# A change to a kernel

A Trainium2 kernel in raw Bass for eight cores. Each change is traced through the code before it is run; then its result is given, and at the end why.

## The inputs

From the reference program:

~~~python
kernel_name = 'mk_decoder_preln_d1_seqx_r8_2d7449'
~~~

The reference program's inputs, by name, type and shape, before any split over the cores:

~~~text
x: float32 [2, 256, 512]
ctx_4096: float32 [2, 512, 512]
L0_attn_norm_w: float32 [512]
L0_attn_in_proj_w: float32 [18560, 512]
L0_attn_conv_w: float32 [10240, 4]
L0_attn_conv_b: float32 [10240]
L0_attn_dt_bias: float32 [128]
L0_attn_A_log: float32 [128]
L0_attn_Dp: float32 [128]
L0_attn_gnorm_w: float32 [8192]
L0_attn_out_proj_w: float32 [512, 8192]
L0_xattn_x1_scale: float32 [1]
L0_xattn_x1_zp: float32 [1]
L0_xattn_x2_scale: float32 [1]
L0_xattn_x2_zp: float32 [1]
L0_ffn_W_up: float32 [512, 512]
L0_ffn_gate_w: float32 [4, 512]
L0_ffn_expert_bias: float32 [4]
L0_ffn_lora_A: float32 [4, 8, 512]
L0_ffn_lora_B: float32 [4, 512, 8]
~~~

## The kernel

This version passes the check below. Parts that the changes do not touch are left out, as marked.

~~~python
from contextlib import ExitStack
import numpy as np
import concourse.bass as bass
from concourse import mybir
P = 128
D_MODEL = 512
HALF = D_MODEL // 2
KT = D_MODEL // P
SEQS, SEQ = 2, 256
CORES = 8
OWN = SEQS * SEQ // CORES
WIN = SEQ
HIST = WIN - OWN
GROUPS = 8
LAST = GROUPS - 1
WARM_UP = 44
FIRST_WARM_UP = 46
SECOND_WARM_UP = 8
GCH = 1024
PAIRS = GCH // P
BLOCK = GCH // 2
HB = 8
HD = 64
DUO = 4 * HD
DUOS = PAIRS // 2
SLOTS = 1 + DUOS
TILES = 1 + PAIRS
WRING = 5
HRAW = 6
QRAW = 5
TAPS = 4
CONVS = 2 + PAIRS
EPS = 1e-5
EXPERTS, RANK = 4, 8
LORA = EXPERTS * RANK
NZ = LORA + EXPERTS
ROUND = float(2 ** 23)
MID = 128.0
MINUS = -1e30
ATANH = (0.33333208142790355, 0.2001076362138231, 0.1400090260932672, 0.14005993539252168)
# ... lines 41 to 43 left out
ACT = mybir.ActivationFunctionType
ALU = mybir.AluOpType
AX_X = mybir.AxisListType.X
def past(eng, s, count):
    if count > 0:
        eng.wait_ge(s, count)
class Steps:
    def __init__(self, sem, names):
        self.sem, self.names, self.made = sem, list(names), 0
    def did(self, ins, name):
        assert self.names[self.made] == name, (self.names[self.made], name)
        self.made += 1
        ins.then_inc(self.sem, 1)
    def until(self, name):
        return self.sem, self.names.index(name) + 1
def decoder_program(nc, x_win, dead_in, w_hid, w_bc, w_gate, w_dt, small_tab, d_tab, gn_tab, w_out, ctx_in, w_up, w_z, lora_b, acs_rows, out):
    with ExitStack() as stack:
        def sem(name):
            return stack.enter_context(nc.semaphore(name))
        top = [(nc.sbuf_base + 63) // 64 * 64]
        def put(name, shape, dt=F32, at=top):
            size = int(np.prod(shape[1:])) * (2 if dt == BF16 else 4)
            t = nc.alloc_sbuf_tensor_at(name, shape, dt, offset=at[0])
            at[0] += (size + 31) // 32 * 32
            return t
# ... lines 69 to 116 left out
        acc = put("acc", [OWN, D_MODEL], at=early)
        n_t = put("n_t", [OWN, D_MODEL], at=early)
        col = put("col", [OWN, D_MODEL], at=early)
# ... lines 120 to 148 left out
        lvl2 = put("lvl2", [P, KT, D_MODEL], BF16)
        wz = put("wz", [P, KT, NZ])
        lb = put("lb", [LORA + 1, D_MODEL])
        up_sum = put("up_sum", [P, D_MODEL])
        z_sum = put("z_sum", [P, NZ])
        ones_bf = put("ones_bf", [P, OWN], BF16)
        inv = put("inv", [P, 3])
        shift = put("shift", [P, 2])
        s12 = put("s12", [P, 4])
        unround = put("unround", [P, 1])
        lvl1_t = put("lvl1_t", [P, KT, OWN], BF16)
        rsum = put("rsum", [OWN, 1])
        stat2 = put("stat2", [OWN, 2, 6])
        mv2 = put("mv2", [OWN, 2, 2])
        var2 = put("var2", [OWN, 2])
        rstd2 = put("rstd2", [OWN, 2])
        aff = put("aff", [OWN, 3])
        n_tt = put("n_tt", [P, KT, OWN])
        logits = put("logits", [OWN, EXPERTS])
        lmax = put("lmax", [OWN, 1])
        hit = put("hit", [OWN, EXPERTS])
        turn = put("turn", [OWN, EXPERTS])
        zm = put("zm", [OWN, LORA + 1])
        zm_t = put("zm_t", [LORA + 1, OWN])
        acc_w = put("acc_w", [P, HALF])
        rstd_w = put("rstd_w", [P, 1])
        res = put("res", [P, HALF])
        assert top[0] <= nc.sbuf_usable_end, (top[0], nc.sbuf_usable_end)
        def bank(name):
            return stack.enter_context(nc.psum_tensor(name, [P, 512], F32))
        ps_p = [bank("ps_p0"), bank("ps_p1")]
        ps_t = [bank("ps_t0"), bank("ps_t1")]
        ps_g, ps_s, ps_d, ps_o = bank("ps_g"), bank("ps_s"), bank("ps_d"), bank("ps_o")
# ... lines 182 to 244 left out
        out_added = sem("out_added")
        scales = Steps(sem("scales"), ("turn0", "turn1", "turn2", "turn3", "unround", "ones",
                                       "inv0", "inv1", "ninv0", "shift0", "shift1", "s", "s_shift1", "s_shift2", "s_both"))
        ctx_scaled = sem("ctx_scaled")
        ctx_rounded = sem("ctx_rounded")
        lvl2_made = sem("lvl2_made")
        pe_tail = Steps(sem("pe_tail"), ("col", "joined", "w_sums", "up_sums", "lvl1_turned0", "lvl1_turned1", "row", "x", "acc_turned", "acc_spread",
                                         "z", "rstd_spread", "zm_turned", "ffn"))
        act_tail = Steps(sem("act_tail"), ("acc", "affine0", "affine1", "lvl1_kept0", "lvl1_kept1", "nt_kept", "acc_w",
                                           "up_sums"))
        pool_sums = Steps(sem("pool_sums"), ("up1", "z1", "up2", "z2", "up3", "z3"))
        pool_tail = Steps(sem("pool_tail"), ("rstd0", "acc_col", "rstd1"))
        vec_tail = Steps(sem("vec_tail"), (
            "col", "stats0", "aggr0", "var0", "naff", "aff0", "aff1", "lvl10", "lvl11", "wz", "rsum", "acc_row", "acc",
            "stats1", "aggr1", "var1", "nmean", "logits", "lmax", "hit", "first", "zm", "rstd_w", "zm_t", "res"))
        def has(g):
            return 0 <= g < GROUPS
        def slot(g, d):
            return SLOTS * g + 1 + d
        def slots(body, start=0):
            for g in range(start, GROUPS + 2):
                for i in range(SLOTS):
                    body(g, i, SLOTS * g + i)
        def tiles_of(k):
            g, i = divmod(k, SLOTS)
            if not has(g):
                return ()
            return (TILES * g,) if i == 0 else (TILES * g + 2 * i - 1, TILES * g + 2 * i)
        def raw_of(n):
            g, t = divmod(n, TILES)
            if t == 0:
                return bc_raw[:, g % 2, 0, :], bc_in[g % 2], 16 * (g // 2 + 1)
            m = DUOS * g + (t - 1) // 2
            return hid_raw[:, m % HRAW, (t - 1) % 2, :], hid_in[m % HRAW], 16 * (m // HRAW + 1)
        def turn_bank(g, at):
            return ps_t[at % 2]
        DUO3, BC, DUO0, DUO1, YT, DUO2 = range(6)
        block = stack.enter_context(nc.Block())
        @block.sync
        def _(sp):
            def load_bc(g):
                past(sp, proj_made, slot(g - 2, -1) + 1)
                sp.dma_start(bc_raw[:, g % 2], w_bc[g]).then_inc(bc_in[g % 2], 16)
            def load_hid(g, d):
                m = DUOS * g + d
                before, part = divmod(m - HRAW, DUOS)
                past(sp, w_lo_made, TILES * before + 1 + 2 * (part + 1))
                sp.dma_start(hid_raw[:, m % HRAW], w_hid[m]).then_inc(hid_in[m % HRAW], 16)
            def load_gate(g):
                first = KT * g + QRAW - KT
                gate_blocks(first, min(first + KT, KT * GROUPS))
            def gate_blocks(first, end):
                for n in range(first, end):
                    past(sp, gate_projected, n - QRAW + 1)
                    sp.dma_start(gate_raw[:, n % QRAW], w_gate[n]).then_inc(gate_in[n % QRAW], 16)
            def load_wo(g):
                first = 4 * g + QRAW - 4
                wo_blocks(first, min(first + 4, 4 * GROUPS))
            def wo_blocks(first, end):
                for n in range(first, end):
                    past(sp, out_made, n - QRAW + 1)
                    sp.dma_start(wo_raw[:, n % QRAW], w_out[n]).then_inc(wo_in[n % QRAW], 16)
            def load_rows(g):
                past(sp, diff_made, g - 1)
                for b in range(2):
                    src = acs_rows[2 * g + b:2 * g + b + 1].to_broadcast([OWN, HB, OWN])
                    sp.dma_start(rows[b * OWN:(b + 1) * OWN, g % 2], src).then_inc(rows_in[g % 2], 16)
# ... lines 312 to 340 left out
            for g in range(1, GROUPS + 1):
# ... lines 342 to 357 left out
                if g == 4:
                    for dst, src in ((wup[:], w_up), (wz[:], w_z), (lb[0:LORA], lora_b)):
                        sp.dma_start(dst, src).then_inc(ffn_in, 16)
            sp.wait_ge(*vec_tail.until("res"))
            sp.dma_start(out[:, 0:HALF], res[0:OWN]).then_inc(stored, 16)
            sp.wait_ge(stored, 32)
        @block.gpsimd
        def _(pool):
# ... lines 366 to 373 left out
            pool_pre.did(nc.gpsimd.memset(osum[:], 0.0), "zero_osum")
            pool.wait_ge(*pool_pre.until("zero_osum"))
            for ap, name in ((ident, "ident"), (ident_bf, "ident_bf")):
                pool_pre.did(nc.gpsimd.affine_select(out=ap[:], in_=ap[:], compare_op=ALU.not_equal, fill=1.0, base=0,
                                                     pattern=[[-1, P]], channel_multiplier=1), name)
            for n, base in enumerate((0, OWN, -OWN)):
                pool_pre.did(nc.gpsimd.affine_select(out=pair[:], in_=pair[:], compare_op=ALU.not_equal, fill=1.0,
                                                     base=base, pattern=[[-1, P]], channel_multiplier=1), f"pair{n}")
                pool.wait_ge(*pool_pre.until(f"pair{n}"))
            pool_pre.did(nc.gpsimd.affine_select(out=upper[:], in_=upper[:], compare_op=ALU.is_ge, fill=0.0, base=0,
                                                 pattern=[[1, P]], channel_multiplier=-1), "upper")
            pool.wait_ge(*pool_pre.until("upper"))
            for b in range(2):
                own = slice(b * OWN, (b + 1) * OWN)
                pool_pre.did(nc.gpsimd.tensor_copy(causal[own, :], upper[own, own]), f"causal{b}")
                pool.wait_ge(*pool_pre.until(f"causal{b}"))
            for b in range(2):
                pool.wait_ge(*vec_pre.until(f"ms{b}"))
                pool_pre.did(nc.gpsimd.tensor_tensor(rms[:, b:b + 1], ms_e[:, b:b + 1], half_f[:, 0:1], ALU.pow),
                             f"scale{b}")
            pool.wait_ge(*vec_pre.until("var"))
            pool_pre.did(nc.gpsimd.tensor_tensor(rstd_t[:], var_e[:], half_f[:, 0:1], ALU.pow), "rstd")
            def low_parts(k):
                for n in tiles_of(k):
                    pool.wait_ge(w_hi_made, n + 1)
                    nc.gpsimd.tensor_tensor(w_lo[:, n % WRING, :], raw_of(n)[0], w_hi[:, n % WRING, :].bitcast(F32),
                                            ALU.subtract).then_inc(w_lo_made, 1)
            def own_differences(g):
                if g:
                    pool.wait_ge(rows_in[g % 2], 32 * ((g + 1) // 2))
                    pool.wait_ge(cb_mixed, g)
                    nc.gpsimd.tensor_tensor(dec[:], rows[:, g % 2],
                                            acs_col[:, g, :].unsqueeze(2).to_broadcast([P, HB, OWN]), ALU.subtract
                                            ).then_inc(diff_made, 1)
                if g == 0:
                    pool.wait_ge(late_tabs_in, 16 * 3)
                past(pool, mix_made, g)
                nc.gpsimd.tensor_tensor(skip[:], pair[:, 0:OWN].unsqueeze(1).to_broadcast([P, HB, OWN]),
                                        d_all[:, g, :].unsqueeze(2).to_broadcast([P, HB, OWN]), ALU.mult
                                        ).then_inc(skip_made, 1)
            def steps_mixed(g):
                pool.wait_ge(cb_mixed, g + 1)
                nc.gpsimd.tensor_tensor(mix[:], mix[:], dt_col[:, g, :].unsqueeze(2).to_broadcast([P, HB, OWN]),
                                        ALU.mult).then_inc(dt_mixed, 1)
            def skip_mixed(g):
                pool.wait_ge(dt_mixed, g + 1)
                pool.wait_ge(skip_made, g + 1)
                nc.gpsimd.tensor_tensor(mix[:], mix[:], skip[:], ALU.add).then_inc(mix_made, 1)
            def group_norm(g):
                pool.wait_ge(ss_kept, g + 1)
                past(pool, out_added, g)
                nc.gpsimd.tensor_tensor(rstd_g[:], ss_g[:], half_f[:, 0:1], ALU.pow).then_inc(rstd_made, 1)
            def weight_sums(k):
                if k == 1:
                    pool.wait_ge(ffn_in, 48)
                else:
                    pool.wait_ge(*pool_sums.until(f"z{k - 1}"))
                for name, to, w in (("up", up_sum, wup), ("z", z_sum, wz)):
                    so_far = w[:, 0, :] if k == 1 else to[:]
                    pool_sums.did(nc.gpsimd.tensor_tensor(to[:], so_far, w[:, k, :], ALU.add), f"{name}{k}")
            def residual():
                pool.wait_ge(w_lo_made, 5)
                pool.wait_ge(*vec_pre.until("ln1"))
                pool_pre.did(nc.gpsimd.tensor_tensor(osum[OWN:P, :], xt[OWN:P, 1, :], ln[OWN:P, 1, :], ALU.add),
                             "residual")
                pool.wait_ge(*pool_pre.until("residual"))
            low_parts(0)
            low_parts(1)
            def step(g, i, k):
                if i == 0 and has(g - 1):
                    steps_mixed(g - 1)
                    skip_mixed(g - 1)
                low_parts(k + 2)
                if k == 0:
                    residual()
                if i == 0:
                    if has(g - 2):
                        group_norm(g - 2)
                if i == (2 if g else 3) and has(g):
                    own_differences(g)
                if g == LAST - 1 and i > 1:
                    weight_sums(i - 1)
            slots(step)
            pool.wait_ge(rstd_made, GROUPS)
            for n in range(2):
                pool.wait_ge(*vec_tail.until(f"var{n}"))
                pool_tail.did(nc.gpsimd.tensor_tensor(rstd2[:, n:n + 1], var2[:, n:n + 1], half_f[0:OWN, 0:1], ALU.pow),
                              f"rstd{n}")
                if n == 0:
                    pool.wait_ge(*vec_tail.until("col"))
                    pool.wait_ge(*act_tail.until("acc"))
                    pool_tail.did(nc.gpsimd.tensor_tensor(acc[:], acc[:], col[:], ALU.add), "acc_col")
        @block.scalar
        def _(act):
            act.dma_start(xt[:, 1], x_win[P:2 * P]).then_inc(x_in[1], 16)
            act.dma_start(small[:], small_tab).then_inc(small_in, 16)
            act.dma_start(dead_row[:], dead_in).then_inc(dead_row_in, 16)
            act.wait_ge(*pool_pre.until("half"))
            act_pre.did(nc.scalar.activation(warm[:], half_f[:], ACT.Exp), "warm")
            def high_part(n):
                raw, loaded, count = raw_of(n)
                act.wait_ge(loaded, count)
                if n >= WRING:
                    g, t = divmod(n - WRING, TILES)
                    act.wait_ge(proj_made, slot(g, -1 if t == 0 else (t - 1) // 2) + 1)
                nc.scalar.activation(w_hi[:, n % WRING, :], raw, ACT.Copy).then_inc(w_hi_made, 1)
            def high_parts(k):
                for n in tiles_of(k):
                    high_part(n)
# ... lines 483 to 507 left out
            def tanh_conv(i, k):
                act.wait_ge(conved, 6 * (k + 1))
                n = WIN + OWN if i == 0 else 2 * WIN
                nc.scalar.activation(ps_p[k % 2][:, 0:n], cacc[:, k % 2, 0:n], ACT.Tanh).then_inc(conv_tanh, 1)
            def keep_cb_old(g):
                act.wait_ge(cb_made, g + 1)
                past(act, yold_made, g)
                nc.scalar.copy(cb_old[:].rearrange("j t i -> j (t i)"), ps_t[BC % 2][:, 0:2 * OWN]
                               ).then_inc(cb_old_made, 1)
            def decay(g):
                act.wait_ge(diff_made, g + 1)
                nc.scalar.activation(dec[:], dec[:], ACT.Relu, scale=-1.0).then_inc(fall_made, 1)
                act.wait_ge(fall_made, g + 1)
                nc.scalar.activation(dec[:], dec[:], ACT.Exp, scale=-1.0).then_inc(decay_made, 1)
            def tanh_gate(g):
                act.wait_ge(gate_projected, KT * (g + 1))
                past(act, gate_made, g)
                nc.scalar.activation(thg[:], ps_g[:], ACT.Tanh, scale=0.5).then_inc(gate_tanh, 1)
            def squares(g):
                for j in range(2 if g == LAST else 1):
                    act.wait_ge(yg_made, g + 1 + j)
                    past(act, ss_summed, g)
                    c = slice(j * DUO, (j + 1) * DUO) if g == LAST else slice(0, BLOCK)
                    nc.scalar.activation(ysq[:, c], yg[:, c], ACT.Square, accum_out=ssq[:, j:j + 1]
                                         ).then_inc(ssq_made, 1)
            def context_scaled(k):
                if k == 0:
                    act.wait_ge(*scales.until("s_both"))
                    act.wait_ge(ctx_loaded, 16)
                nc.scalar.activation(ctx_raw[:, k], ctx_raw[:, k], ACT.Relu, scale=inv[:, 1:2], bias=cst[:, 3:4]
                                     ).then_inc(ctx_scaled, 1)
            def context_levels(k):
                act.wait_ge(ctx_rounded, k + 1)
                nc.scalar.activation(lvl2[:, k], ctx_raw[:, k], ACT.Identity, bias=unround[:, 0:1]
                                     ).then_inc(lvl2_made, 1)
# ... lines 543 to 559 left out
            def step_falls():
                act.wait_ge(*vec_pre.until("dt"))
                act.wait_ge(*act_pre.until("neg_a"))
                act_pre.did(nc.scalar.activation(ac_h[:], dt_h[:], ACT.Copy, scale=neg_a[:, 0:1]), "ac")
                act_pre.did(nc.scalar.activation(colsrc[:, 1], dt_h[:, HIST:WIN].unsqueeze(1).to_broadcast([P, 2, OWN]),
                                                 ACT.Copy), "dt_twice")
            def old_factors():
                act.wait_ge(*pe_pre.until("tables"))
                turned_f = [ps_s[:, j * P:(j + 1) * P].rearrange("t (g d h) -> t g d h", d=DUOS, h=4) for j in range(3)]
                act_pre.did(nc.scalar.copy(f_tab[:, :, :, 0, :], turned_f[0]), "tab_f0")
                for b in range(2):
                    duos = slice(2 * b, 2 * b + 2)
                    act_pre.did(nc.scalar.copy(f_tab[:, :, duos, 1, :], turned_f[1 + b][:, :, duos, :]), f"tab_f{b + 1}")
# ... lines 573 to 588 left out
            def step(g, i, k):
                if k == 0:
                    step_sizes()
                if has(g):
                    tap(g, i, k)
                if k == 0:
                    step_squares()
                    high_parts(2)
                if k:
                    high_parts(k + 2)
                if k == SLOTS - 1:
                    decay(0)
                if k == 2:
                    factors()
                if k == 3:
                    old_factors()
                    own_columns()
                if i == 2 and has(g):
                    keep_cb_old(g)
                if i == 3 and 2 <= g <= KT + 1:
                    context_scaled(g - 2)
                if i == 3 and has(g - 1):
                    squares(g - 1)
                if i == 4 and 2 <= g <= KT + 1:
                    context_levels(g - 2)
                if has(g):
                    tanh_conv(i, k)
                if i == 3 and 0 < g < LAST:
                    tanh_gate(g)
                if i == 3 and has(g) and g:
                    decay(g)
                if i == 3 and g == LAST:
                    tanh_gate(g)
                if k == SLOTS:
                    tanh_gate(0)
                if k == 1:
                    step_falls()
            slots(step)
            act.wait_ge(*vec_tail.until("stats0"))
            act_tail.did(nc.scalar.copy(acc[:], ps_p[0][0:OWN, :]), "acc")
            act.wait_ge(*vec_tail.until("aff1"))
            for j in range(2):
                c = slice(j * HALF, (j + 1) * HALF)
                act_tail.did(nc.scalar.activation(n_t[:, c], ps_p[0][0:OWN, c], ACT.Relu, scale=aff[:, 0:1],
                                                  bias=aff[:, 1:2]), f"affine{j}")
            for j in range(2):
                act.wait_ge(*pe_tail.until(f"lvl1_turned{j}"))
                act_tail.did(nc.scalar.activation(lvl1_t[:, 2 * j:2 * j + 2].rearrange("d k t -> d (k t)"),
                                                  ps_t[j][:, 0:2 * OWN], ACT.Identity, bias=unround[:, 0:1]),
                             f"lvl1_kept{j}")
            act.wait_ge(*pe_tail.until("acc_turned"))
            act_tail.did(nc.scalar.copy(n_tt[:].rearrange("d k t -> d (k t)"), ps_t[0][:, 0:KT * OWN]), "nt_kept")
            act.wait_ge(*pe_tail.until("acc_spread"))
            act_tail.did(nc.scalar.copy(acc_w[:], ps_p[1][:, 0:HALF]), "acc_w")
            act.wait_ge(*pe_tail.until("up_sums"))
            act_tail.did(nc.scalar.copy(lb[LORA:LORA + 1, :], ps_o[LORA:LORA + 1, :]), "up_sums")
            act.wait_ge(*vec_tail.until("res"))
            act.dma_start(out[:, HALF:D_MODEL], res[OWN:P]).then_inc(stored, 16)
        @block.tensor
        def _(pe):
            def three(dst, hi, lo, k, first, last):
                nc.tensor.matmul(dst, hi, h_hi[:, k, :], start=first, stop=False)
                nc.tensor.matmul(dst, lo, h_hi[:, k, :], start=False, stop=False)
                return nc.tensor.matmul(dst, hi, h_lo[:, k, :], start=False, stop=last)
            def keep_warm(bank, n):
                for _ in range(n):
                    nc.tensor.matmul(bank[:, 0:P], ident_bf[:], ident_bf[:], start=True, stop=True)
# ... lines 656 to 730 left out
            def turn_duo(g, d, at):
                k = slot(g, d)
                pe.wait_ge(silu_made, k + 1)
                if at == DUO3:
                    past(pe, yt_kept, g)
                    past(pe, hcf_made, DUOS * g + 1)
                elif at == DUO0:
                    past(pe, hcf_made, DUOS * g)
                elif at == DUO1:
                    pe.wait_ge(cb_old_made, g + 1)
                    pe.wait_ge(cb_made, g + 1)
                else:
                    pe.wait_ge(hcf_made, DUOS * g + 2)
                for c in range(2):
                    for t in range(2):
                        ins = nc.tensor.transpose(ps_t[at % 2][:, (2 * c + t) * P:(2 * c + t + 1) * P],
                                                  hid[:, k % 2, t, c * P:(c + 1) * P], ident[:])
                ins.then_inc(turned, 1)
            def from_old(g, duos=(0, 1)):
                pe.wait_ge(cb_old_made, g + 1)
                pe.wait_ge(hcf_made, DUOS * g + 2 + duos[-1] + 1)
                past(pe, yold_scaled, g + duos[0])
                if g == 0:
                    pe.wait_ge(*act_pre.until("tab_c5"))
                n = len(duos) * DUO
                at = slice(duos[0] * DUO, duos[0] * DUO + n)
                for t, rows in ((0, (slice(0, P),) * 2), (1, (slice(OWN, P), slice(0, OWN)))):
                    for b, part in enumerate(rows):
                        dst = ps_s[b * OWN:(b + 1) * OWN, at].rearrange("i (d c) -> i d c", c=DUO)
                        ins = nc.tensor.matmul(dst, cb_old[part, t, :],
                                               hcf[part, g % 2, 2 * b + duos[0]:2 * b + duos[-1] + 1, t, :],
                                               start=(t == 0), stop=(t == 1))
                ins.then_inc(yold_made, 1)
            def among_own(g, heads=range(HB)):
                pe.wait_ge(mix_made, g + 1)
                past(pe, ysum_made, g + heads[0] // 4)
                past(pe, ss_kept, g if g == LAST else g - 1)
                for h in heads:
                    for b in range(2):
                        own = slice(b * OWN, (b + 1) * OWN)
                        ins = nc.tensor.matmul(ps_d[own, h * HD:(h + 1) * HD], mix[own, h, :],
                                               hcf[own, g % 2, 2 * b + h // 4, 1, (h % 4) * HD:(h % 4 + 1) * HD],
                                               start=True, stop=True)
                ins.then_inc(ydiag_made, 1)
# ... lines 775 to 784 left out
            def turn_y(g):
                pe.wait_ge(yg_made, g + 1)
                pe.wait_ge(hcf_made, DUOS * (g + 1) + (1 if has(g + 1) else 0))
                for s in range(4):
                    ins = nc.tensor.transpose(ps_t[YT % 2][:, s * P:(s + 1) * P], yg[:, s * P:(s + 1) * P], ident[:])
                ins.then_inc(y_turned, 1)
            def turn_last_y(j):
                pe.wait_ge(yg_made, LAST + 1 + j)
                pe.wait_ge(hcf_made, DUOS * LAST + 3)
                past(pe, yt_kept, LAST + j)
                for s in (2 * j, 2 * j + 1):
                    ins = nc.tensor.transpose(ps_t[1][:, s * P:(s + 1) * P], yg[:, s * P:(s + 1) * P], ident[:])
                ins.then_inc(y_turned, 1)
# ... lines 798 to 805 left out
            def project_out(g, parts=range(4)):
                if g < LAST:
                    past(pe, out_added, g)
                else:
                    pe.wait_ge(gate_made, GROUPS)
                bank = ps_g if g == LAST else ps_o
                for s in parts:
                    n = 4 * g + s
                    pe.wait_ge(yt_kept, g + 1 + (s // 2 if g == LAST else 0))
                    pe.wait_ge(wo_in[n % QRAW], 16 * (n // QRAW + 1))
                    for b in range(2):
                        ins = nc.tensor.matmul(bank[b * OWN:(b + 1) * OWN, :], y_t[:, s, b, :],
                                               wo_raw[:, n % QRAW, b, :], start=(s == 0), stop=(s == 3))
                    ins.then_inc(out_made, 1)
            def column_sums():
                pe.wait_ge(lvl2_made, KT)
                past(pe, silu_made, SLOTS * GROUPS)
                for k in range(KT):
                    ins = nc.tensor.matmul(ps_p[1][0:OWN, :], ones_bf[:], lvl2[:, k, :], start=(k == 0),
                                           stop=(k == KT - 1))
                pe_tail.did(ins, "col")
            def sum_weights():
                pe.wait_ge(*pool_sums.until("z3"))
                pe_tail.did(nc.tensor.matmul(ps_d[:, P:P + NZ], one_row[:, 0:P], z_sum[:], start=True, stop=True),
                            "w_sums")
                pe_tail.did(nc.tensor.matmul(ps_o[0:OWN, :], one_row[:, 0:OWN], up_sum[:], start=True, stop=True),
                            "up_sums")
            def step(g, i, k):
                c = g - 1
                if k == 0:
                    project_steps()
                if has(g):
                    project(g, i, k)
                if i == 0:
                    if has(g - 2) and g - 2 < LAST - 1:
                        sum_squares(g - 2)
                        project_out(g - 2)
                    if c == 0:
                        project_gate(c, range(KT // 2, KT))
                    if has(c):
                        turn_duo(c, 3, DUO3)
                    if c == LAST:
                        turn_last_y(0)
                        from_old(LAST, (1,))
                        among_own(LAST, range(HB // 2, HB))
                        project_out(LAST, range(1))
                        turn_last_y(1)
                        project_out(LAST, range(1, 2))
                        project_out(LAST, range(2, 3))
                        sum_squares(LAST)
                        project_out(LAST, range(3, 4))
                        column_sums()
                if i == 1:
                    if has(c) and c < LAST:
                        from_old(c)
                        among_own(c)
                    if has(g) and g:
                        products_bc(g)
                if k == 1:
                    project_gate(g, range(1))
                if i == 2:
                    if g == 0:
                        project_gate(g, range(1, KT // 2))
                        products_bc(g)
                    elif has(g):
                        turn_duo(g, 0, DUO0)
                if i == 3:
                    if has(g) and g:
                        project_gate(g)
                    if g == 0:
                        turn_duo(g, 0, DUO0)
                        own_rows()
                        turn_tables()
                    if has(g):
                        turn_duo(g, 1, DUO1)
                    if has(c) and c < LAST:
                        turn_y(c)
                if i == 4:
                    if g == LAST:
                        sum_squares(c)
                        project_out(c, range(2))
                    if has(g):
                        turn_duo(g, 2, DUO2)
                    if g == LAST:
                        project_out(c, range(2, 4))
                        from_old(g, (0,))
                        among_own(g, range(HB // 2))
            slots(step)
            pe.wait_ge(out_added, GROUPS)
            pe_tail.did(nc.tensor.matmul(ps_p[0][0:OWN, :], pair[:, 0:OWN], osum[:], start=True, stop=True), "joined")
            sum_weights()
            for j in range(2):
                pe.wait_ge(*vec_tail.until(f"lvl1{j}"))
                for k in (2 * j, 2 * j + 1):
                    ins = nc.tensor.transpose(ps_t[j][:, (k % 2) * OWN:(k % 2 + 1) * OWN], n_t[:, k * P:(k + 1) * P],
                                              ident[0:OWN, 0:OWN])
                pe_tail.did(ins, f"lvl1_turned{j}")
            for j in range(2):
                pe.wait_ge(*act_tail.until(f"lvl1_kept{j}"))
                for k in (2 * j, 2 * j + 1):
                    row = nc.tensor.matmul(ps_s[0:OWN, 0:1], lvl1_t[:, k, :], ones_bf[:, 0:1], start=(k == 0),
                                           stop=(k == KT - 1))
                if j:
                    pe_tail.did(row, "row")
                for k in (2 * j, 2 * j + 1):
                    ins = nc.tensor.matmul(ps_g[0:OWN, :], lvl1_t[:, k, :], lvl2[:, k, :], start=(k == 0),
                                           stop=(k == KT - 1))
            pe_tail.did(ins, "x")
            halves = [(slice(b * OWN, (b + 1) * OWN), slice(b * HALF, (b + 1) * HALF)) for b in range(2)]
            pe.wait_ge(*vec_tail.until("acc"))
            for k in range(KT):
                ins = nc.tensor.transpose(ps_t[0][:, k * OWN:(k + 1) * OWN], acc[:, k * P:(k + 1) * P],
                                          ident[0:OWN, 0:OWN])
            pe_tail.did(ins, "acc_turned")
            for to, c in halves:
                ins = nc.tensor.matmul(ps_p[1][to, 0:HALF], ident[0:OWN, 0:OWN], acc[:, c], start=True, stop=True)
            pe_tail.did(ins, "acc_spread")
            pe.wait_ge(*act_tail.until("nt_kept"))
            for k in range(KT):
                ins = nc.tensor.matmul(ps_d[0:OWN, 0:NZ], n_tt[:, k, :], wz[:, k, :], start=(k == 0),
                                       stop=(k == KT - 1))
            pe_tail.did(ins, "z")
            for k in range(KT):
                if k == KT - 1:
                    pe.wait_ge(*pool_tail.until("rstd1"))
                    pe_tail.did(nc.tensor.matmul(ps_p[0][:, 0:1], pair[0:OWN, :], rstd2[:, 1:2], start=True, stop=True),
                                "rstd_spread")
                    pe.wait_ge(*vec_tail.until("zm"))
                    pe_tail.did(nc.tensor.transpose(ps_t[1][0:LORA + 1, 0:OWN], zm[:], ident[0:OWN, 0:OWN]),
                                "zm_turned")
                for to, c in halves:
                    nc.tensor.matmul(ps_s[to, 0:HALF], n_tt[:, k, :], wup[:, k, c], start=(k == 0), stop=False)
            pe.wait_ge(*vec_tail.until("zm_t"))
            pe.wait_ge(*act_tail.until("up_sums"))
            for to, c in halves:
                ins = nc.tensor.matmul(ps_s[to, 0:HALF], zm_t[:], lb[:, c], start=False, stop=True)
            pe_tail.did(ins, "ffn")
        @block.vector
        def _(dve):
            def after(steps, name):
                dve.wait_ge(*steps.until(name))
# ... lines 947 to 991 left out
            def conv(g, i, k):
                dve.wait_ge(tapped, k + 1)
                src = ps_p[k % 2]
                for j in range(1, TAPS):
                    for t in range(2):
# ... lines 997 to 1005 left out
                        nc.vector.scalar_tensor_tensor(
                            out=dst, in0=seen, scalar=conv_all[:, g, c, TAPS - 1 - j:TAPS - j], in1=dst,
                            op0=ALU.mult, op1=ALU.add).then_inc(conved, 1)
            def silu(k):
                g, i = divmod(k, SLOTS)
# ... lines 1011 to 1028 left out
                ins.then_inc(silu_made, 1)
            def keep_hid(g, d, at):
                dve.wait_ge(turned, slot(g, d) + 1)
                past(dve, ydiag_made, g - 1)
                nc.vector.tensor_tensor(
                    hcf[:, g % 2, d].rearrange("t c (h p) -> t (c h) p", h=4),
                    ps_t[at % 2][:].rearrange("t (s p) -> t s p", s=8),
                    f_tab[:, g, d].rearrange("t c h -> t (c h)").unsqueeze(2).to_broadcast([P, 8, HD]), ALU.mult
                ).then_inc(hcf_made, 1)
            def keep_cb(g):
                dve.wait_ge(turned, slot(g, -1) + 1)
                if g == 0:
                    after(pool_pre, "causal1")
                past(dve, cb_mixed, g)
                nc.vector.tensor_tensor(cb[:], ps_t[BC % 2][:, 2 * P:2 * P + OWN], causal[:], ALU.mult
                                        ).then_inc(cb_made, 1)
            def mix_cb(g):
                dve.wait_ge(decay_made, g + 1)
                dve.wait_ge(cb_made, g + 1)
                past(dve, ydiag_made, g)
                nc.vector.tensor_tensor(mix[:], dec[:], cb[:].unsqueeze(1).to_broadcast([P, HB, OWN]), ALU.mult
                                        ).then_inc(cb_mixed, 1)
            def outputs(g):
# ... lines 1052 to 1059 left out
                dve.wait_ge(yold_scaled, g + 1)
                nc.vector.tensor_tensor(y_sum[:], ps_d[:], y_old[:], ALU.add).then_inc(ysum_made, 1)
                dve.wait_ge(ysum_made, g + 1)
                dve.wait_ge(gate_made, g + 1)
                past(dve, y_turned, g)
                past(dve, ssq_made, g)
                nc.vector.tensor_tensor(yg[:], y_sum[:], gate[:], ALU.mult).then_inc(yg_made, 1)
            def last_old(j):
                dve.wait_ge(yold_made, LAST + 1 + j)
                c, h = slice(j * DUO, (j + 1) * DUO), slice(4 * j, 4 * j + 4)
                nc.vector.tensor_tensor(y_old[:, c].rearrange("i (h p) -> i h p", h=4),
                                        ps_s[:, c].rearrange("i (h p) -> i h p", h=4),
                                        eacs_col[:, LAST, h].unsqueeze(2).to_broadcast([P, 4, HD]), ALU.mult
                                        ).then_inc(yold_scaled, 1)
            def last_sum(j):
                c = slice(j * DUO, (j + 1) * DUO)
                dve.wait_ge(ydiag_made, LAST + 1 + j)
                dve.wait_ge(yold_scaled, LAST + 1 + j)
                nc.vector.tensor_tensor(y_sum[:, c], ps_d[:, c], y_old[:, c], ALU.add).then_inc(ysum_made, 1)
                dve.wait_ge(ysum_made, LAST + 1 + j)
                dve.wait_ge(gate_made, LAST + 1)
                dve.wait_ge(y_turned, LAST)
                dve.wait_ge(ssq_made, LAST)
                nc.vector.tensor_tensor(yg[:, c], y_sum[:, c], gate[:, c], ALU.mult).then_inc(yg_made, 1)
            def keep_last_y(j):
                dve.wait_ge(y_turned, LAST + 1 + j)
                dve.wait_ge(out_made, 4 * LAST)
                nc.vector.tensor_tensor(
                    y_t[:, 2 * j:2 * j + 2].rearrange("c s b i -> c (s b) i"),
                    ps_t[1][:, j * DUO:(j + 1) * DUO].rearrange("c (s i) -> c s i", s=4),
                    gn_all[:, LAST, 4 * j:4 * j + 4].unsqueeze(2).to_broadcast([P, 4, OWN]), ALU.mult
                ).then_inc(yt_kept, 1)
# ... lines 1092 to 1099 left out
            def silu_gate(g):
                dve.wait_ge(gate_tanh, g + 1)
                past(dve, yg_made, g)
                nc.vector.scalar_tensor_tensor(out=gate[:], in0=thg[:], scalar=1.0, in1=ps_g[:], op0=ALU.add,
                                               op1=ALU.mult).then_inc(gate_made, 1)
            def keep_squares(g):
                dve.wait_ge(ss_summed, g + 1)
                past(dve, rstd_made, g)
                nc.vector.tensor_scalar(ss_g[:], ps_d[:, 0:1], 1.0 / GCH, 4 * EPS, ALU.mult, ALU.add
                                        ).then_inc(ss_kept, 1)
            def add_out(g):
                dve.wait_ge(out_made, 4 * (g + 1))
                dve.wait_ge(rstd_made, g + 1)
                if g:
                    dve.wait_ge(out_added, g)
                else:
                    after(pool_pre, "residual")
                nc.vector.scalar_tensor_tensor(out=osum[:], in0=(ps_g if g == LAST else ps_o)[:],
                                               scalar=rstd_g[:, 0:1], in1=osum[:],
                                               op0=ALU.mult, op1=ALU.add).then_inc(out_added, 1)
            def softplus_start():
                after(act_pre, "ex")
                vec_pre.did(nc.vector.tensor_scalar_add(poly[:], ex, 2.0), "ex2")
                after(vec_pre, "ex2")
                vec_pre.did(nc.vector.reciprocal(recip[:], poly[:]), "recip")
                after(vec_pre, "recip")
                vec_pre.did(nc.vector.tensor_tensor(z, ex, recip[:], ALU.mult), "z")
# ... lines 1127 to 1136 left out
            def softplus_dt():
                after(vec_pre, "log1p")
                after(act_pre, "dtx")
                vec_pre.did(nc.vector.scalar_tensor_tensor(out=dt_h[:], in0=poly[:], scalar=2.0, in1=dtx,
                                                           op0=ALU.mult, op1=ALU.add), "dt")
            def softplus_sums():
                after(act_pre, "ac")
                for t, name in ((slice(0, HIST), "acs_old"), (slice(HIST, WIN), "acs_own")):
                    vec_pre.did(nc.vector.tensor_tensor_scan(acs_h[:, t], one_row[:, 0:t.stop - t.start], ac_h[:, t],
                                                             0.0, ALU.mult, ALU.add), name)
            def first_differences():
                after(pe_pre, "rows")
                after(act_pre, "tab_c1")
                nc.vector.tensor_tensor(dec[:], ps_o[:].rearrange("j (h i) -> j h i", h=HB),
                                        acs_col[:, 0, :].unsqueeze(2).to_broadcast([P, HB, OWN]), ALU.subtract
                                        ).then_inc(diff_made, 1)
            def factors():
                after(act_pre, "fex")
                vec_pre.did(nc.vector.tensor_tensor(fsrc[:, 0:P], fex[:, 0:P], dt_h[:, 0:P], ALU.mult), "f0")
                after(pool_pre, "ones_f1")
                vec_pre.did(nc.vector.tensor_tensor(fsrc[:, P + OWN:P + 2 * OWN], fex[:, P:HIST], dt_h[:, P:HIST],
                                                    ALU.mult), "f1")
            def context_rounded(k):
                dve.wait_ge(ctx_scaled, k + 1)
                nc.vector.tensor_scalar(ctx_raw[:, k], ctx_raw[:, k], 255.0, ROUND, ALU.min, ALU.add
                                        ).then_inc(ctx_rounded, 1)
            def tail(ins, name):
                vec_tail.did(ins, name)
            def column_part():
                after(pe_tail, "col")
                tail(nc.vector.tensor_scalar(col[:], ps_p[1][0:OWN, :], s12[0:OWN, 1:2], s12[0:OWN, 3:4], ALU.mult,
                                             ALU.add), "col")
            def step(g, i, k):
                c = g - 1
                if k == 3:
                    factors()
                if k >= 2 and has((k - 1) // SLOTS):
                    silu(k - 1)
                if k == 0:
                    softplus_start()
                if k == SLOTS - 1:
# ... lines 1178 to 1199 left out
                if k == 1:
                    softplus_dt()
                if i == 0:
                    if has(g - 2) and g - 2 < LAST - 1:
                        keep_squares(g - 2)
                    if has(c) and c < LAST:
                        keep_hid(c, 3, DUO3)
                    if c == LAST:
                        last_old(0)
                        last_sum(0)
                        keep_hid(c, 3, DUO3)
                        keep_last_y(0)
                        last_old(1)
                        last_sum(1)
                        keep_last_y(1)
                        add_out(LAST - 1)
                        keep_squares(LAST)
                        add_out(LAST)
                    if c == 0:
                        silu_gate(c)
                if i == 1:
                    if has(g) and g:
# ... lines 1222 to 1238 left out
                if i == 4:
                    if has(g):
                        keep_hid(g, 2, DUO2)
                    if 0 < g < LAST:
                        mix_cb(g)
            slots(step)
            def statistics(n, src):
                tail(nc.vector.bn_stats(stat2[:, n, :], src), f"stats{n}")
                after(vec_tail, f"stats{n}")
                tail(nc.vector.bn_aggr(mv2[:, n, :], stat2[:, n, :]), f"aggr{n}")
                after(vec_tail, f"aggr{n}")
                tail(nc.vector.tensor_scalar_add(var2[:, n:n + 1], mv2[:, n, 1:2], EPS), f"var{n}")
                if n:
                    tail(nc.vector.tensor_scalar_mul(zm[:, LORA:LORA + 1], mv2[:, n, 0:1], -1.0), "nmean")
                after(pool_tail, f"rstd{n}")
            column_part()
            after(pe_tail, "joined")
            statistics(0, ps_p[0][0:OWN, :])
            tail(nc.vector.tensor_tensor(aff[:, 2:3], rstd2[:, 0:1], inv[0:OWN, 2:3], ALU.mult), "naff")
            tail(nc.vector.tensor_tensor(aff[:, 0:1], rstd2[:, 0:1], inv[0:OWN, 0:1], ALU.mult), "aff0")
            after(vec_tail, "naff")
            tail(nc.vector.scalar_tensor_tensor(out=aff[:, 1:2], in0=mv2[:, 0, 0:1], scalar=aff[:, 2:3],
                                                in1=cst[0:OWN, 1:2], op0=ALU.mult, op1=ALU.add), "aff1")
            for j, c in enumerate((slice(0, HALF), slice(HALF, D_MODEL))):
                after(act_tail, f"affine{j}")
                tail(nc.vector.tensor_scalar(n_t[:, c], n_t[:, c], ROUND, ROUND + 255.0, ALU.add, ALU.min), f"lvl1{j}")
            after(pe_tail, "w_sums")
            tail(nc.vector.scalar_tensor_tensor(out=wz[:], in0=ps_d[:, P:P + NZ].unsqueeze(1).to_broadcast([P, KT, NZ]),
                                                scalar=-1.0 / D_MODEL, in1=wz[:], op0=ALU.mult, op1=ALU.add), "wz")
            after(pe_tail, "row")
            tail(nc.vector.tensor_scalar(rsum[:], ps_s[0:OWN, 0:1], s12[0:OWN, 2:3], None, ALU.mult), "rsum")
            after(vec_tail, "rsum")
            after(pool_tail, "acc_col")
            tail(nc.vector.tensor_scalar(acc[:], acc[:], rsum[:, 0:1], None, ALU.add), "acc_row")
            after(pe_tail, "x")
            after(vec_tail, "acc_row")
            tail(nc.vector.scalar_tensor_tensor(out=acc[:], in0=ps_g[0:OWN, :], scalar=s12[0:OWN, 0:1], in1=acc[:],
                                                op0=ALU.mult, op1=ALU.add), "acc")
            after(vec_tail, "acc")
            statistics(1, acc[:])
            after(pe_tail, "z")
            tail(nc.vector.scalar_tensor_tensor(out=logits[:], in0=ps_d[0:OWN, LORA:NZ], scalar=rstd2[:, 1:2],
                                                in1=cst[0:OWN, 4:8], op0=ALU.mult, op1=ALU.add), "logits")
            after(vec_tail, "logits")
            tail(nc.vector.tensor_reduce(lmax[:], logits[:], AX_X, ALU.max), "lmax")
            after(vec_tail, "lmax")
            tail(nc.vector.scalar_tensor_tensor(out=hit[:], in0=logits[:], scalar=lmax[:, 0:1], in1=turn[:],
                                                op0=ALU.is_equal, op1=ALU.mult), "hit")
            after(vec_tail, "hit")
            tail(nc.vector.tensor_reduce(lmax[:], hit[:], AX_X, ALU.max), "first")
# ... lines 1289 to 1295 left out
            tail(nc.vector.tensor_copy(rstd_w[:], ps_p[0][:, 0:1]), "rstd_w")
            after(pe_tail, "zm_turned")
            tail(nc.vector.tensor_copy(zm_t[:], ps_t[1][0:LORA + 1, 0:OWN]), "zm_t")
# ... lines 1299 to 1303 left out
def kernel(**inputs):
# ... lines 1305 to 1309 left out
    def stationary(rows):
        n = rows.shape[0] // P
        return rows.reshape(n, P, KT, P).transpose(0, 3, 2, 1).reshape(n, P, D_MODEL)
# ... lines 1313 to 1340 left out
    for core in range(CORES):
        seq, part = divmod(core, SEQ // OWN)
        before = HIST - part * OWN
# ... lines 1344 to 1353 left out
    for name in order:
        value = own_inputs[0].get(name, shared.get(name))
        args.append(nc.dram_tensor("in_" + name, value.shape, F32, kind="ExternalInput").ap())
    acs_rows = nc.dram_tensor("acs_rows", (2 * GROUPS, HB, OWN), F32, kind="Internal").ap()
    out = nc.dram_tensor("out", (OWN, D_MODEL), F32, kind="ExternalOutput").ap()
# ... lines 1359 to 1363 left out
~~~

## The check

Each version is built for the chip and then run in the instruction-level simulator with its race detector on. The run must end, and the outputs must be finite and agree with the reference within bounds. A version can fail by a data race, a semaphore race, a deadlock, NaN or inf, wrong values, a read of memory that it has not written, or a refusal by the build. The simulator fills memory that was never written with NaN and refuses most reads of bytes that still belong to an earlier tile. The race detector takes semaphore waits and drains, with what follows from them, as order. Queue order serves between TensorE's matmuls and transposes, except in the row-tile case below; on another engine it does not order a compute instruction's write after an earlier compute instruction's read, whatever the distance. It also counts as data races, when nothing orders them, two engines on one PSUM bank and 32-partition quadrant, reads included; two matmuls from different row tiles of one tiling mode into one bank and quadrant; and two Pool instructions in which different Q7 cores both read or both write the same 16 partitions, the cores being counted from each operand's start partition. A wait on an engine's compute instruction covers its earlier compute instructions. Most reads of SBUF or PSUM bytes last written under another tensor's name are refused, padding included.

## Change 1, to the kernel above

~~~diff
--- before.py
+++ after.py
@@ -16,6 +16,7 @@
 WARM_UP = 44
 FIRST_WARM_UP = 46
 SECOND_WARM_UP = 8
+TAIL_WARM_UP = 28
 GCH = 1024
 PAIRS = GCH // P
 BLOCK = GCH // 2
@@ -157,7 +158,7 @@
         s12 = put("s12", [P, 4])
         unround = put("unround", [P, 1])
         lvl1_t = put("lvl1_t", [P, KT, OWN], BF16)
-        rsum = put("rsum", [OWN, 1])
+        rsum = put("rsum", [P, 1])
         stat2 = put("stat2", [OWN, 2, 6])
         mv2 = put("mv2", [OWN, 2, 2])
         var2 = put("var2", [OWN, 2])
@@ -253,10 +254,10 @@
         act_tail = Steps(sem("act_tail"), ("acc", "affine0", "affine1", "lvl1_kept0", "lvl1_kept1", "nt_kept", "acc_w",
                                            "up_sums"))
         pool_sums = Steps(sem("pool_sums"), ("up1", "z1", "up2", "z2", "up3", "z3"))
-        pool_tail = Steps(sem("pool_tail"), ("rstd0", "acc_col", "rstd1"))
+        pool_tail = Steps(sem("pool_tail"), ("rstd0", "rstd1"))
         vec_tail = Steps(sem("vec_tail"), (
-            "col", "stats0", "aggr0", "var0", "naff", "aff0", "aff1", "lvl10", "lvl11", "wz", "rsum", "acc_row", "acc",
-            "stats1", "aggr1", "var1", "nmean", "logits", "lmax", "hit", "first", "zm", "rstd_w", "zm_t", "res"))
+            "col", "stats0", "aggr0", "var0", "naff", "aff0", "aff1", "lvl10", "lvl11", "wz", "acc_col", "acc",
+            "stats1", "aggr1", "var1", "nmean", "rsum", "logits", "lmax", "hit", "first", "zm", "rstd_w", "zm_t", "res"))
         def has(g):
             return 0 <= g < GROUPS
         def slot(g, d):
@@ -459,10 +460,6 @@
                 pool.wait_ge(*vec_tail.until(f"var{n}"))
                 pool_tail.did(nc.gpsimd.tensor_tensor(rstd2[:, n:n + 1], var2[:, n:n + 1], half_f[0:OWN, 0:1], ALU.pow),
                               f"rstd{n}")
-                if n == 0:
-                    pool.wait_ge(*vec_tail.until("col"))
-                    pool.wait_ge(*act_tail.until("acc"))
-                    pool_tail.did(nc.gpsimd.tensor_tensor(acc[:], acc[:], col[:], ALU.add), "acc_col")
         @block.scalar
         def _(act):
             act.dma_start(xt[:, 1], x_win[P:2 * P]).then_inc(x_in[1], 16)
@@ -639,7 +636,8 @@
             act.wait_ge(*pe_tail.until("acc_turned"))
             act_tail.did(nc.scalar.copy(n_tt[:].rearrange("d k t -> d (k t)"), ps_t[0][:, 0:KT * OWN]), "nt_kept")
             act.wait_ge(*pe_tail.until("acc_spread"))
-            act_tail.did(nc.scalar.copy(acc_w[:], ps_p[1][:, 0:HALF]), "acc_w")
+            act.wait_ge(*vec_tail.until("rsum"))
+            act_tail.did(nc.scalar.activation(acc_w[:], ps_p[1][:, 0:HALF], ACT.Identity, bias=rsum[:, 0:1]), "acc_w")
             act.wait_ge(*pe_tail.until("up_sums"))
             act_tail.did(nc.scalar.copy(lb[LORA:LORA + 1, :], ps_o[LORA:LORA + 1, :]), "up_sums")
             act.wait_ge(*vec_tail.until("res"))
@@ -845,9 +843,10 @@
                     if has(c):
                         turn_duo(c, 3, DUO3)
                     if c == LAST:
-                        turn_last_y(0)
+                        among_own(LAST, range(HB // 2))
                         from_old(LAST, (1,))
                         among_own(LAST, range(HB // 2, HB))
+                        turn_last_y(0)
                         project_out(LAST, range(1))
                         turn_last_y(1)
                         project_out(LAST, range(1, 2))
@@ -889,11 +888,11 @@
                     if g == LAST:
                         project_out(c, range(2, 4))
                         from_old(g, (0,))
-                        among_own(g, range(HB // 2))
             slots(step)
             pe.wait_ge(out_added, GROUPS)
             pe_tail.did(nc.tensor.matmul(ps_p[0][0:OWN, :], pair[:, 0:OWN], osum[:], start=True, stop=True), "joined")
             sum_weights()
+            keep_warm(ps_t[1], TAIL_WARM_UP)
             for j in range(2):
                 pe.wait_ge(*vec_tail.until(f"lvl1{j}"))
                 for k in (2 * j, 2 * j + 1):
@@ -903,8 +902,9 @@
             for j in range(2):
                 pe.wait_ge(*act_tail.until(f"lvl1_kept{j}"))
                 for k in (2 * j, 2 * j + 1):
-                    row = nc.tensor.matmul(ps_s[0:OWN, 0:1], lvl1_t[:, k, :], ones_bf[:, 0:1], start=(k == 0),
-                                           stop=(k == KT - 1))
+                    for b in range(2):
+                        row = nc.tensor.matmul(ps_s[b * OWN:(b + 1) * OWN, 0:1], lvl1_t[:, k, :], ones_bf[:, 0:1],
+                                               start=(k == 0), stop=(k == KT - 1))
                 if j:
                     pe_tail.did(row, "row")
                 for k in (2 * j, 2 * j + 1):
@@ -1164,8 +1164,7 @@
                 vec_tail.did(ins, name)
             def column_part():
                 after(pe_tail, "col")
-                tail(nc.vector.tensor_scalar(col[:], ps_p[1][0:OWN, :], s12[0:OWN, 1:2], s12[0:OWN, 3:4], ALU.mult,
-                                             ALU.add), "col")
+                tail(nc.vector.tensor_scalar(col[:], ps_p[1][0:OWN, :], s12[0:OWN, 1:2], None, ALU.mult), "col")
             def step(g, i, k):
                 c = g - 1
                 if k == 3:
@@ -1206,10 +1205,10 @@
                         keep_hid(c, 3, DUO3)
                     if c == LAST:
                         last_old(0)
+                        keep_hid(c, 3, DUO3)
                         last_sum(0)
-                        keep_hid(c, 3, DUO3)
+                        last_old(1)
                         keep_last_y(0)
-                        last_old(1)
                         last_sum(1)
                         keep_last_y(1)
                         add_out(LAST - 1)
@@ -1250,6 +1249,9 @@
                 tail(nc.vector.tensor_scalar_add(var2[:, n:n + 1], mv2[:, n, 1:2], EPS), f"var{n}")
                 if n:
                     tail(nc.vector.tensor_scalar_mul(zm[:, LORA:LORA + 1], mv2[:, n, 0:1], -1.0), "nmean")
+                    after(pe_tail, "row")
+                    tail(nc.vector.tensor_scalar(rsum[:], ps_s[:, 0:1], s12[:, 2:3], s12[:, 3:4], ALU.mult, ALU.add),
+                         "rsum")
                 after(pool_tail, f"rstd{n}")
             column_part()
             after(pe_tail, "joined")
@@ -1265,13 +1267,11 @@
             after(pe_tail, "w_sums")
             tail(nc.vector.scalar_tensor_tensor(out=wz[:], in0=ps_d[:, P:P + NZ].unsqueeze(1).to_broadcast([P, KT, NZ]),
                                                 scalar=-1.0 / D_MODEL, in1=wz[:], op0=ALU.mult, op1=ALU.add), "wz")
-            after(pe_tail, "row")
-            tail(nc.vector.tensor_scalar(rsum[:], ps_s[0:OWN, 0:1], s12[0:OWN, 2:3], None, ALU.mult), "rsum")
-            after(vec_tail, "rsum")
-            after(pool_tail, "acc_col")
-            tail(nc.vector.tensor_scalar(acc[:], acc[:], rsum[:, 0:1], None, ALU.add), "acc_row")
+            after(vec_tail, "col")
+            after(act_tail, "acc")
+            tail(nc.vector.tensor_tensor(acc[:], acc[:], col[:], ALU.add), "acc_col")
             after(pe_tail, "x")
-            after(vec_tail, "acc_row")
+            after(vec_tail, "acc_col")
             tail(nc.vector.scalar_tensor_tensor(out=acc[:], in0=ps_g[0:OWN, :], scalar=s12[0:OWN, 0:1], in1=acc[:],
                                                 op0=ALU.mult, op1=ALU.add), "acc")
             after(vec_tail, "acc")
~~~

### Trace

1. The diff, hunk by hunk.
- `TAIL_WARM_UP = 28` is added.
- `rsum` grows from [OWN, 1] to [P, 1], that is 64 to 128 partitions at the same bytes per partition.
- `pool_tail` loses "acc_col". `vec_tail` loses the early "rsum" and "acc_row", gains "acc_col" after "wz", and has "rsum" after "nmean".
- Pool loses the `acc += col` add with its waits on "col" and act "acc".
- ScalarE "acc_w" becomes an Identity with `bias=rsum[:, 0:1]`, after a wait on "rsum".
- PE moves the first half of `among_own(LAST)` from (g=7, i=4) to (g=8, i=0), after `turn_duo(7, 3)`. `turn_last_y(0)` moves behind the second half.
- PE adds `keep_warm(ps_t[1], 28)` after `sum_weights()`.
- The row matmul runs for b=0,1 into `ps_s[b*OWN:(b+1)*OWN, 0:1]`.
- `col` drops `s12[:, 3]`.
- DVE at c == LAST reorders `keep_hid`, `last_sum(0)`, `last_old(1)` and `keep_last_y(0)`.
- `rsum` moves into `statistics(1)`, and the `acc` add moves to DVE.

2. Does the reorder at the last group deadlock? With DUOS = 4, `among_own(7, heads 0-3)` waits for mix_made 8, ysum_made 7 and ss_kept 7. Pool makes mix_made 8 at its (8, 0) step without needing any later PE work. DVE `last_old(0)` needs yold_made 8, which is `from_old(7, (0,))`, still at (7, 4). `keep_hid(7, 3)` needs the transpose that PE issues first in (8, 0), and raises hcf_made to 32. `last_sum(0)` needs ydiag_made 8, the moved half. `from_old(7, (1,))` needs hcf_made 32 and yold_scaled 8, both already produced. `last_old(1)` needs yold_made 9. The second half of `among_own` needs ysum_made 8. `turn_last_y(0)` needs yg_made 8, and `keep_last_y(0)` needs y_turned 8 and out_made 28. `last_sum(1)` then raises yg_made to 9 for `turn_last_y(1)`. No cycle exists.

3. Are operands ready for the moved halves? Heads 0-3 read `hcf` duos 0 and 2; `from_old(7, (0,))` has already waited for hcf_made 31. Heads 4-7 read duos 1 and 3, covered by 32. Bank `ps_d` is held by `last_sum(0)` until ysum_made 8, on which the second half waits. Bank `ps_s` is held by `last_old(0)` until yold_scaled 8, on which `from_old(7, (1,))` waits. `sum_squares` is left out, but it stays after `turn_last_y(1)`, which waited for yg_made 9. This hunk closes.

4. Does `keep_warm` hit a reader of `ps_t[1]`? The last earlier reader is `keep_last_y(1)`; `project_out(LAST, range(2, 3))` waits for yt_kept 9. The next reader, ScalarE "lvl1_kept1", waits for "lvl1_turned1", issued after the warm matmuls. `ident_bf` is used at full 128 rows and the later transposes at rows 0-63, so they are not two row tiles of one mode. Closed by the yt_kept wait.

5. Do the step names match? DVE issues col, stats0, aggr0, var0, naff, aff0, aff1, lvl10, lvl11, wz, acc_col, acc, stats1, aggr1, var1, nmean, rsum, logits, as the list has it. Pool issues rstd0, rstd1. The printed part of the list agrees.

6. The add on DVE keeps `after(vec_tail, "col")` and `after(act_tail, "acc")`. ScalarE "acc" waits only for "stats0", so it arrives. The "acc" update waits for "acc_col". The read after write is ordered.

7. Are values kept? `acc` now lacks the per-row `rsum` and the `s_both` constant during the second normalisation. Both are constant along a row, so the centred row and its variance are the same; "nmean" uses the same unshifted mean, with `wz` centred by its column sums. The residual gets them back through the bias on `acc_w`. Partition b*64+i of `acc_w` holds token i, and the row matmuls put its sum on both halves. The values agree in intent.

8. Is `s12` written on 64-127? It is allocated [P, 4]; its writer is in `quant_scales`, which is left out, so the point stays unproved. Its order is sound: `context_scaled(0)` waits for "s_both", and `lvl2_made` leads from there to "col".

9. The row groups: k=0..3, b=0 on quadrants 0-1 and b=1 on quadrants 2-3. The Trainium skill's PSUM page clears written bits per bank and quadrant, so the two open groups do not disturb each other. "row" sits on k=3, b=1, and a wait on it covers the others.

10. Now the lifetime of `ps_s` column 0. It is read by `tail(nc.vector.tensor_scalar(rsum[:], ps_s[:, 0:1], ...), "rsum")`. The next writer on PE is `nc.tensor.matmul(ps_s[to, 0:HALF], n_tt[:, k, :], wup[:, k, c], start=(k == 0), stop=False)`, covering partitions 0-127, columns 0-255, column 0 included. What makes PE wait for the read? Before the change DVE did "rsum" before "acc", and PE's `pe.wait_ge(*vec_tail.until("acc"))` covered it.

11. After the change "acc" is the 12th step of `vec_tail` and "rsum" the 17th. PE's waits from "x" to the first `ps_s` write are: "acc" (count 12), then ScalarE "nt_kept". ScalarE reaches "nt_kept" after "lvl1_kept1" and "acc_turned"; its new wait on "rsum" comes after that, in front of "acc_w". So nothing transitively holds "rsum".

12. The first later waits that could cover it are `pool_tail.until("rstd1")` and "zm", both inside `if k == KT - 1`, at k=3. Pool's "rstd1" waits only for "var1" (count 15), so even that would miss it. The matmuls of k=0, 1 and 2 have been issued by then. At k=0, `start=True` overwrites column 0.

13. So the DVE read and the PE write share bytes, bank and all four quadrants with no order. DVE's "rsum" follows stats1, aggr1, var1 and nmean, while PE does four transposes, two spreads and the "z" matmuls, so the two run in the same stretch. If PE wins, `rsum` reads a partial product. The Trainium skill's PSUM page also names a TensorE write beside a VectorE read of one bank and quadrant as a collision.

14. Other remaining access: `acc_w` reads `rsum` behind its wait, and "res" follows "acc_w" in lines left out. `rsum` is written once, under its own name.

15. Weighing: the reordered tail, the warm-up, the step lists and the algebra hold. The removed cover on `ps_s` is missing on every schedule, since no printed wait replaces it, and all PE lines between are printed. The forecast is a data race between DVE "rsum" and the first up-projection matmuls into `ps_s`.

Verdict before the run: it fails with a data race (chance of passing: 4 in 100).

### Result

The version failed with a data race.

~~~text
PsumBankConflict: PSUM bank conflict (core 0): DVE READ(ps_s) and the earlier PE WRITE(ps_s) both use PSUM bank 5, partitions 0-31, and nothing orders them: the earlier instruction is PE instruction #1544 and engine DVE is only synchronized with PE instructions through #1529.
Prior Instruction I-3305 :  PE Matmult out=[dt.float32@ps_s_set:[[512, 64], [1, 256]]] in=[dt.float32@wup_91_set+1024:[[2048, 128], [1, 256]], dt.float32@n_tt_140_set+128:[[256, 128], [1, 64]]] start_tensor_calc=False stop_tensor_calc=False tile_size=(128, 64) tile_position=(0, 0) 
Current Instruction I-4385 : DVE TensorScalarPtr wait:S[pe_tail]>=7 out=[dt.float32@rsum_134_set:[[1, 128], [1, 1]]] in=[dt.float32@ps_s_set:[[512, 128], [1, 1]], dt.float32@s12_131_set+2:[[4, 128], [1, 1]], dt.float32@s12_131_set+3:[[4, 128], [1, 1]]] op0=AluOpType.mult reverse0=False op1=AluOpType.add reverse1=False apply_transpose=False is_tensor_scalar_addr=False is_scalar_tensor_tensor=False is_tensor_tensor_scan=False negate_second_output=False  update:S[vec_tail]++1
~~~

## Trying a fix

Steps 10 to 13 found it. Instruction #1529 ends "x"; four transposes, two spreads, four "z" matmuls and two matmuls each for k=0 and k=1 follow, so #1544 is k=2, first half, on `ps_s`. PE must wait for "rsum" before k=0.

~~~diff
--- before.py
+++ after.py
@@ -926,4 +926,5 @@
                                        stop=(k == KT - 1))
             pe_tail.did(ins, "z")
+            pe.wait_ge(*vec_tail.until("rsum"))
             for k in range(KT):
                 if k == KT - 1:
~~~

Every up-projection write now follows the DVE read of `ps_s`, on all quadrants. No cycle arises: "rsum" needs "row", "x" and earlier DVE steps, all issued by PE before the new wait, and it stands ahead of DVE's wait for "rstd1". No count or space changes. The remaining risk is a fault hidden by the first, chiefly whether left-out lines write `s12` on partitions 64-127, which the wider `rsum` now reads; that keeps the forecast short of certain. Chance of passing: 92 in 100.

The patched version passed the check.

The run confirms that the wait on "rsum" in front of k=0 ends the conflict on `ps_s` and builds no deadlock; the patched version was not run on a chip. It is a cure, with no more order than the shared bank needs. It gives up the overlap of DVE's steps up to "rsum" with the matmuls of k=0 to 2. Moving "rsum" back ahead of "acc" would also serve, but would take back part of the change.

## Why change 1 failed

The rule that decides comes from the check: two engines on one PSUM bank and quadrant need an order, reads included. Before the change "rsum" stood ahead of "acc" on DVE, so PE's wait on "acc" covered the read. On a chip the results could be wrong: by the Trainium skill's PSUM page a collision mostly gives readers wrong data, and k=0 with `start=True` overwrites column 0 if it comes before the read.

The trace in hindsight. The forecast of a data race was right, and steps 10 to 13 decided it. Step 8 rested on `quant_scales`, which is left out, and step 14 on left-out lines for "res". The pass of the patched version, which keeps the reordered last group, the warm-up and the step lists, settles those doubts, and that `s12` can be read on all 128 partitions, for the simulator only.

To carry over. When a PSUM read moves later in an engine's step list, recount which other engine's wait covered it, and check that the next access to that bank and quadrant from another engine is still ordered after the read, by a direct wait or through other engines.
